# A change to a kernel

A Trainium2 kernel in Tile for eight cores. Each change is traced through the code before it is run; then its result is given, and at the end why.

## The inputs

From the reference program:

~~~python
kernel_name = 'mk_conv_seq_d1_conv_nchw256_86b073'
~~~

The reference program's inputs, by name, type and shape, before any split over the cores:

~~~text
x: bfloat16 [32, 256, 56, 56]
L0_conv_w1: bfloat16 [128, 128, 3, 3]
L0_conv_w2: bfloat16 [128, 128, 3, 3]
L0_conv_bn1_gamma: bfloat16 [128]
L0_conv_bn1_beta: bfloat16 [128]
L0_conv_bn1_mean: bfloat16 [128]
L0_conv_bn1_var: bfloat16 [128]
L0_conv_bn2_gamma: bfloat16 [128]
L0_conv_bn2_beta: bfloat16 [128]
L0_conv_bn2_mean: bfloat16 [128]
L0_conv_bn2_var: bfloat16 [128]
L0_conv_move0_bias: bfloat16 [128]
L0_conv_move1_bias: bfloat16 [128]
~~~

## The kernel

This version passes the check below.

~~~python
from concourse import mybir, bass
from concourse.libnrt import PhysicalAddress, logical_to_physical_core_id
from concourse.kernels.custom_comms.operand import get_peer_info
from concourse.masks import make_identity
BF = mybir.dt.bfloat16
F32 = mybir.dt.float32
OP = mybir.AluOpType
ACTF = mybir.ActivationFunctionType
EPS = 1e-5
NI = 4
HW = 56 * 56
CH = HW // 2
NCHUNK = 6 + 3 * NI
SLOTS = 4
ROWS = 7
G = 56 // ROWS
N = ROWS * 56
def input_shard_spec():
    return {}
def addr(arm, lg):
    return PhysicalAddress.from_phys(
        logical_to_physical_core_id(lg, arm.node_id_4), node_id=arm.node_id_4
    )
def kernel(tc, ins, outs):
    nc = tc.nc
    out = outs[0]
    x = ins["x"]
    ov = out.rearrange("(s k) (j f) h w -> k f j s (h w)", k=NI, f=4)
    pid = nc.sync.partition_id()
    root = pid == 0
    with (
        tc.sbuf_pool(name="const", bufs=1) as cst,
        tc.sbuf_pool(name="data", bufs=1) as dat,
        tc.sbuf_pool(name="work", bufs=3) as wk,
        tc.sbuf_pool(name="landp", bufs=SLOTS) as lp,
        tc.psum_pool(name="ps", bufs=5) as pp,
        tc.psum_pool(name="pss", bufs=1) as pss,
    ):
        A = [dat.tile([128, HW], BF, name=f"a{k}") for k in range(NI)]
        X2 = [[dat.tile([128, CH], BF, name=f"x2{k}{h}") for h in range(2)] for k in range(NI)]
        PU = [[dat.tile([128, CH], BF, name=f"pu{k}{h}") for h in range(2)] for k in range(NI // 2)]
        BA = [dat.tile([128, 58, 58], BF, name=f"ba{k}") for k in range(2)]
        BX = [dat.tile([128, 58, 58], BF, name=f"bx{k}") for k in range(2)]
        FA = dat.tile([128, HW], BF, name="fa")
        FX = dat.tile([128, CH], BF, name="fx")
        ident = cst.tile([128, 128], BF, name="ident")
        make_identity(nc, ident[:])
        prm = cst.tile([8, 128], BF, name="prm")
        prb = cst.tile([2, 128], BF, name="prb")
        pub = cst.tile([128, 2], BF, name="pub")
        w1r = cst.tile([128, 1152], BF, name="w1r")
        w2r = cst.tile([128, 1152], BF, name="w2r")
        xf = x.rearrange("b c h w -> b c (h w)")
        worker, feeder = pid != 0, pid == 1
        apid = nc.scalar.partition_id()
        gfeeder = nc.gpsimd.partition_id() == 1
        def own(k, lo, hi, p=pid):
            return xf[bass.ds(p * NI + k, 1), lo:hi, :].rearrange("o c f -> (o c) f")
        def half(h):
            return slice(CH * h, CH * h + CH)
        def load_pu(i, h, q=nc.sync, p=pid):
            for b in range(2):
                q.dma_start(
                    out=PU[i][h][64 * b : 64 * b + 64, :], in_=own(2 * i + b, 192, 256, p)[:, half(h)]
                )
        def load_x2(k, q=nc.sync, p=pid, **kw):
            for h in range(2):
                q.dma_start(out=X2[k][h][64:128, :], in_=own(k, 128, 192, p)[:, half(h)], **kw)
        def vec(n):
            return ins["L0_conv_" + n].rearrange("(o c) -> o c", o=1)
        bu0 = ins["L0_conv_move0_bias"].rearrange("(c o) -> c o", o=1)[64:128]
        bo1 = ins["L0_conv_move1_bias"].rearrange("(c t) -> c t", t=2)[:, 1:2]
        w2v = ins["L0_conv_w2"].rearrange("(j t) i h w -> t j (i h w)", t=2)
        def bias_pu(i, h):
            p = PU[i][h][:]
            nc.vector.tensor_scalar(p, p, pubf[:, 0:1], pubf[:, 1:2], OP.add, OP.add)
        def bias_x2(k):
            for h in range(2):
                p = X2[k][h][64:128, :]
                nc.vector.tensor_scalar(p, p, b0x, None, OP.add)
        def border(t):
            nc.vector.memset(t[:, 0:1, :], 0.0)
            nc.vector.memset(t[:, 57:58, :], 0.0)
            nc.vector.memset(t[:, 1:57, 0:1], 0.0)
            nc.vector.memset(t[:, 1:57, 57:58], 0.0)
        pubf = cst.tile([128, 2], F32, name="pubf")
        def weights(wr, permute, nm):
            wb = cst.tile([128, 9, 128], BF, name="wb")
            wT = cst.tile([128, 9, 128], BF, name=f"wT{nm}")
            if permute:
                o = wb[:].rearrange("p k (t j) -> p k t j", t=2)
                i = wr[:].rearrange("p (j t k) -> p k t j", t=2, k=9)
                for k in range(9):
                    nc.vector.tensor_scalar(o[:, k], i[:, k], 0.0, 0.5, OP.is_ge, OP.subtract)
            else:
                i = wr[:].rearrange("p (c k) -> p k c", k=9)
                nc.vector.tensor_scalar(wb[:], i, 0.0, 0.5, OP.is_ge, OP.subtract)
            pt = pss.tile([128, 2, 8, 128], BF, name="pt")
            ptf = pt[:].rearrange("p a b c -> p (a b) c")
            for k in range(9):
                nc.tensor.transpose(ptf[:, k], wb[:, k], ident[:])
            nc.vector.tensor_copy(wT[:, 0:5], ptf[:, 0:5])
            nc.scalar.copy(wT[:, 5:9], ptf[:, 5:9])
            return wT
        def binarize(dst, src, r0, r1):
            nc.vector.tensor_scalar(
                dst[:, 1 + r0 : 1 + r1, 1:57],
                src.rearrange("p (h w) -> p h w", w=56),
                0.0, 0.5, OP.is_ge, OP.subtract,
            )
        def binarize_a(k, h):
            binarize(BA[k % 2], A[k][:, half(h)], 28 * h, 28 * h + 28)
        b0x = b1e = s1 = c1 = s2 = c2 = hi1 = lo1 = w1T = w2T = None
        def conv(wT, src, g):
            ps = pp.tile([128, ROWS, 56], F32, name="ps")
            for k in range(9):
                dy, dx = divmod(k, 3)
                nc.tensor.matmul(
                    ps[:], lhsT=wT[:, k], rhs=src[:, ROWS * g + dy : ROWS * g + dy + ROWS, dx : dx + 56],
                    start=(k == 0), stop=(k == 8),
                )
            return ps
        gp = nc.gpsimd
        SYNC = mybir.DependencyInfo(mybir.DependencyClass.Sync, mybir.DependencyReason.DATA)
        def route(src, dst):
            i = get_peer_info(src, dst)
            return i.peer_pid, i.peer_routing_id, i.peer_dma_mask
        def arms():
            for arm in gp.switch_core_id(n=256):
                r = arm.logical % 8
                yield arm, r, [addr(arm, arm.logical - r + q) for q in range(8)]
        def signal(sem, local, arm, to, release):
            p, rid, mask = route(arm.pa, to)
            gp.remote_sem_update(sem, local, p, rid, mask & -mask, release=release)
        def transfer(dst, src, sem, local, arm, to):
            p, rid, mask = route(arm.pa, to)
            gp.remote_dma(dst, src, sem, local, p, rid, mask)
            return mask.bit_count()
        def top_up(sem, n):
            if n:
                gp.sem_inc(sem, n)
        slots = []
        ends = []
        def credit():
            i = len(slots)
            land = lp.tile([128, 7, CH], BF, name="land")
            cr = tc.alloc_semaphore(f"credit{i}")
            told = tc.alloc_semaphore(f"told{i}")
            slots.append((land, cr))
            ends.append((told, 7))
            now = tc.alloc_semaphore(f"now{i}")
            with tc.tile_critical(name=f"credit{i}", done={(now, 1): [land[:]]}):
                gp.clobber_nop([gp.lower_ap(land[:])])
                gp.sem_inc(now, 1)
                for arm, r, peers in arms():
                    if r == 0:
                        for q in range(1, 8):
                            signal(cr, told, arm, peers[q], [land[:]])
                    else:
                        top_up(told, 7)
        stores = []
        def store(land, parts):
            done = []
            for dst, src in parts:
                d = nc.sync.dma_start(out=dst, in_=src, cond=root)
                if len(stores) >= 2:
                    for e in stores[-2]:
                        tc.add_manual_dep(d.ins, e.ins.name, SYNC)
                done.append(d)
            stores.append(done)
        sent = [0]
        def send(tile, pieces, parts, credits=0):
            i = sent[0]
            sent[0] += 1
            while len(slots) < credits:
                credit()
            if i == len(slots):
                slots.append((lp.tile([128, 7, CH], BF, name="land"), None))
            land, cr = slots[i]
            got = tc.alloc_semaphore(f"got{i}")
            out_ = tc.alloc_semaphore(f"out{i}")
            n = len(pieces)
            ends.append((out_, 16 * n))
            issued = tc.alloc_semaphore(f"issued{i}")
            with tc.tile_critical(
                name=f"send{i}", done={(issued, 1): [land[:], tile[:]]}
            ):
                gp.clobber_nop([gp.lower_ap(land[:])])
                gp.keepalive_nop([gp.lower_ap(src) for _, _, src in pieces])
                for arm, r, peers in arms():
                    if r:
                        if cr is not None:
                            gp.wait_ge(cr, 1)
                        m = 0
                        for p0, p1, src in pieces:
                            w = src.shape[-1]
                            m += transfer(land[p0:p1, r - 1, 0:w], src, got, out_, arm, peers[0])
                        top_up(out_, 16 * n - m)
                        top_up(got, 80 * n)
                    else:
                        top_up(out_, 16 * n)
                gp.sem_inc(issued, 1)
            seen = tc.alloc_semaphore(f"seen{i}")
            with tc.tile_critical(name=f"arrived{i}", done={(seen, 1): [land[:]]}):
                nc.sync.clobber_nop([nc.sync.lower_ap(land[:])])
                nc.sync.wait_ge(got, 80 * n)
                nc.sync.sem_inc(seen, 1)
            store(land, parts(land))
        fsem = {}
        def feed(k):
            got, out_, done = (tc.alloc_semaphore(f"f{n}{k}") for n in ("got", "out", "issued"))
            fsem[k] = got, out_
            parts = [(A[k][:], FA[:])]
            parts += [(X2[k][h][64:128, :], FX[64 * h : 64 * h + 64, :]) for h in range(2)]
            with tc.tile_critical(
                name=f"feed{k}", done={(done, 1): [A[k][:], X2[k][0][:], X2[k][1][:], FA[:], FX[:]]}
            ):
                gp.clobber_nop([gp.lower_ap(d) for d, _ in parts])
                gp.keepalive_nop([gp.lower_ap(d) for _, d in parts])
                for arm, r, peers in arms():
                    if r == 1:
                        assert 48 == sum(transfer(d, f, got, out_, arm, peers[0]) for d, f in parts)
                    else:
                        top_up(out_, 48)
                    if r:
                        top_up(got, 48)
                gp.sem_inc(done, 1)
        def fed(k):
            seen = tc.alloc_semaphore(f"fed{k}")
            with tc.tile_critical(
                name=f"fed{k}", done={(seen, 1): [A[k][:], X2[k][0][:], X2[k][1][:]]}
            ):
                gp.clobber_nop([gp.lower_ap(t) for t in (A[k][:], X2[k][0][64:128, :], X2[k][1][64:128, :])])
                gp.wait_ge(fsem[k][0], 48)
                gp.sem_inc(seen, 1)
        def stage(k, q=nc.gpsimd):
            if k > 1:
                free = tc.alloc_semaphore(f"free{k}")
                with tc.tile_critical(name=f"free{k}", done={(free, 1): [FA[:], FX[:]]}):
                    gp.clobber_nop([gp.lower_ap(t[:]) for t in (FA, FX)])
                    gp.wait_ge(fsem[k - 1][1], 48)
                    gp.sem_inc(free, 1)
            c = feeder if q is nc.sync else gfeeder
            q.dma_start(out=FA[:], in_=xf[k, 0:128, :], cond=c)
            for h in range(2):
                q.dma_start(out=FX[64 * h : 64 * h + 64, :], in_=xf[k, 128:192, half(h)], cond=c)
        def load(k):
            nc.sync.dma_start(out=A[k][:], in_=own(k, 0, 128), cond=worker)
            load_x2(k, cond=worker)
        def st(dst, src):
            nc.sync.dma_start(out=dst, in_=src, cond=root)
        def send_p(i, h, c0, c1_, credits=0):
            cs = slice(CH * h + c0, CH * h + c1_)
            def parts(land):
                return [
                    (ov[2 * i + b, 3][:, 1:, cs], land[64 * b : 64 * b + 64, :, 0 : c1_ - c0])
                    for b in range(2)
                ]
            send(PU[i][h], [(0, 128, PU[i][h][:, c0:c1_])], parts, credits)
        def own_p(i, h):
            for b in range(2):
                st(ov[2 * i + b, 3][:, 0, half(h)], PU[i][h][64 * b : 64 * b + 64, :])
        def send_q(k, credits):
            def parts(land):
                return [(ov[k, 1][:, 1:, half(h)], land[64 * h : 64 * h + 64]) for h in range(2)]
            a = A[k]
            send(a, [(64 * h, 64 * h + 64, a[64:128, half(h)]) for h in range(2)], parts, credits)
            st(ov[k, 1][:, 0, :], a[64:128, :])
        def send_r(k, h, credits):
            x2 = X2[k][h]
            def parts(land):
                return [(ov[k, 2 * q][:, 1:, half(h)], land[64 * q : 64 * q + 64]) for q in range(2)]
            send(x2, [(0, 128, x2[:])], parts, credits)
            for q in range(2):
                st(ov[k, 2 * q][:, 0, half(h)], x2[64 * q : 64 * q + 64, :])
        def evict(ps, s, c):
            t = wk.tile([128, N], F32, name="t")
            nc.scalar.activation(
                t[:], ps[:].rearrange("p h w -> p (h w)"), ACTF.Identity, bias=c[:], scale=s[:]
            )
            return t
        def conv1(k, mid=None):
            a, bx = A[k], BX[k % 2]
            for g in range(G):
                cs = slice(N * g, N * g + N)
                x2 = X2[k][g // (G // 2)][:, N * (g % (G // 2)) : N * (g % (G // 2)) + N]
                t = evict(conv(w1T, BA[k % 2], g), s1, c1)
                nc.vector.tensor_tensor(a[:, cs], t[:], a[:, cs], OP.add)
                nc.vector.tensor_scalar(x2[0:64], a[0:64, cs], 1.0, -1.0, OP.min, OP.max)
                nc.vector.tensor_scalar(
                    a[64:128, cs], a[64:128, cs], hi1[64:128], lo1[64:128], OP.min, OP.max
                )
                binarize(bx, x2, ROWS * g, ROWS * g + ROWS)
                if g == G // 2 and mid:
                    mid()
        def conv2(k, credits, mid=None):
            bx = BX[k % 2]
            for g in range(G):
                x2 = X2[k][g // (G // 2)][:, N * (g % (G // 2)) : N * (g % (G // 2)) + N]
                t = evict(conv(w2T, bx, g), s2, c2)
                nc.vector.tensor_tensor(x2, t[:], x2, OP.add)
                nc.vector.tensor_scalar(x2, x2, 1.0, -1.0, OP.min, OP.max)
                if g == G // 2 - 1:
                    send_r(k, 0, credits[0])
                if g == G // 2 and mid:
                    mid()
            send_r(k, 1, credits[1])
        def prepare(k):
            for h in range(2):
                binarize_a(k, h)
            bias_x2(k)
        with tc.manual_schedule():
            load_pu(0, 0)
            for h, q in enumerate((nc.scalar, nc.gpsimd)):
                q.dma_start(out=pub[64 * h : 64 * h + 64, 0:1], in_=bu0)
                q.dma_start(out=pub[64 * h : 64 * h + 64, 1:2], in_=bo1)
            nc.sync.dma_start(
                out=w1r[:], in_=ins["L0_conv_w1"].rearrange("o i h w -> o (i h w)")
            )
            for h in range(2):
                nc.sync.dma_start(out=A[0][:, half(h)], in_=own(0, 0, 128)[:, half(h)])
            for i, n in enumerate(["move0_bias", "move1_bias"]):
                nc.scalar.dma_start(out=prb[i : i + 1, :], in_=vec(n))
            for m, base in ((1, 0), (2, 4)):
                for i, n in enumerate(["gamma", "beta", "mean", "var"]):
                    nc.gpsimd.dma_start(out=prm[base + i : base + i + 1, :], in_=vec(f"bn{m}_{n}"))
            load_pu(0, 1)
            load_x2(0, nc.scalar, apid)
            for t in range(2):
                nc.scalar.dma_start(out=w2r[64 * t : 64 * t + 64, :], in_=w2v[t])
            load_pu(1, 0)
            border(BA[0])
            nc.vector.tensor_copy(pubf[:], pub[:])
            bias_pu(0, 0)
            w1T = weights(w1r, False, "1")
            for h in range(2):
                binarize_a(0, h)
            own_p(0, 0)
            send_p(0, 0, 0, 392)
            load_pu(1, 1)
            send_p(0, 0, 392, 784)
            bias_pu(0, 1)
            stage(1, nc.sync)
            load(1)
            send_p(0, 0, 784, CH)
            load(2)
            send_p(0, 1, 0, CH)
            own_p(0, 1)
            load(3)
            pq = pss.tile([128, 6, 16], F32, name="pq")
            pr2 = prm[:].rearrange("r (j t) -> r t j", t=2)
            prb2 = prb[:].rearrange("r (j t) -> r t j", t=2)
            def columns(q, c0, rows, lo, hi):
                nc.tensor.matmul(
                    pq[0:64, q, c0 : c0 + rows], lhsT=lo, rhs=ident[0:rows, 0:rows], start=True, stop=True
                )
                nc.tensor.matmul(
                    pq[64:128, q, c0 : c0 + rows], lhsT=hi, rhs=ident[0:rows, 0:rows], start=True, stop=True
                )
            bl, bu, be, bo = prb[:, 0:64], prb[:, 64:128], prb2[:, 0], prb2[:, 1]
            for q, h in enumerate((bu, bo, bl, be)):
                columns(q, 0, 2, h, h)
            bv = cst.tile([128, 4, 2], F32, name="bv")
            nc.vector.tensor_copy(bv[:], pq[:, 0:4, 0:2])
            b0x, b1e = bv[64:128, 2, 0:1], bv[64:128, 3, 1:2]
            pq2 = pss.tile([128, 6, 16], F32, name="pq")
            pq = pq2
            columns(4, 0, 8, prm[:, 0:64], prm[:, 64:128])
            columns(5, 0, 8, pr2[:, 0], pr2[:, 1])
            pv = cst.tile([128, 2, 8], F32, name="pv")
            nc.vector.tensor_copy(pv[:], pq[:, 4:6, 0:8])
            sd = cst.tile([128, 2], F32, name="sd")
            for q in range(2):
                nc.vector.tensor_scalar(sd[:, q : q + 1], pv[:, q, 4 * q + 3 : 4 * q + 4], EPS, None, OP.add)
            nc.scalar.activation(sd[:], sd[:], ACTF.Sqrt)
            nc.vector.reciprocal(sd[:], sd[:])
            def bn_vectors(q, nm):
                inv = cst.tile([128, 1], F32, name=f"inv{nm}")
                s = cst.tile([128, 1], F32, name=f"s{nm}")
                c = cst.tile([128, 1], F32, name=f"c{nm}")
                gamma, beta, mean = (pv[:, q, 4 * q + i : 4 * q + i + 1] for i in range(3))
                nc.vector.tensor_tensor(inv[:], gamma, sd[:, q : q + 1], OP.mult)
                nc.vector.tensor_scalar(s[:], inv[:], 4.0, None, OP.mult)
                nc.vector.tensor_tensor(c[:], mean, inv[:], OP.mult)
                nc.vector.tensor_tensor(c[:], beta, c[:], OP.subtract)
                return s, c
            s1, c1 = bn_vectors(0, "1")
            s2, c2 = bn_vectors(1, "2")
            hi1 = cst.tile([128, 1], F32, name="hi1")
            lo1 = cst.tile([128, 1], F32, name="lo1")
            nc.vector.memset(hi1[0:64], 1.0)
            nc.vector.memset(lo1[0:64], -1.0)
            nc.vector.tensor_scalar(hi1[64:128], b1e, 1.0, None, OP.add)
            nc.vector.tensor_scalar(lo1[64:128], b1e, -1.0, None, OP.add)
            nc.vector.tensor_tensor(c1[64:128], c1[64:128], b1e, OP.add)
            border(BX[0])
            bias_x2(0)
            bias_pu(1, 0)
            bias_pu(1, 1)
            send_p(1, 0, 0, CH, 5)
            own_p(1, 0)
            feed(1)
            send_p(1, 1, 0, CH, 6)
            own_p(1, 1)
            border(BA[1])
            border(BX[1])
            fed(1)
            stage(2)
            conv1(0)
            w2T = weights(w2r, True, "2")
            send_q(0, 8)
            feed(2)
            conv2(0, (9, 10), lambda: prepare(1))
            fed(2)
            stage(3)
            conv1(1, lambda: prepare(2))
            send_q(1, 11)
            feed(3)
            conv1(2)
            send_q(2, 12)
            fed(3)
            conv2(1, (13, 14), lambda: prepare(3))
            conv1(3)
            send_q(3, 16)
            conv2(2, (17, 18))
            conv2(3, (18, 18))
            fin = tc.alloc_semaphore("fin")
            with tc.tile_critical(name="fin", done={(fin, 1): [FA[:], FX[:]]}):
                gp.keepalive_nop([gp.lower_ap(FA[:]), gp.lower_ap(FX[:])])
                for sem, n in ends + [(fsem[k][1], 48) for k in fsem]:
                    gp.wait_ge(sem, n)
                gp.sem_inc(fin, 1)
~~~

## The check

Each version is built for the chip and then run in the instruction-level simulator with its race detector on. The run must end, and the outputs must be finite and agree with the reference within bounds. A version can fail by a data race, a semaphore race, a deadlock, NaN or inf, wrong values, a read of memory that it has not written, or a refusal by the build. The simulator fills memory that was never written with NaN and refuses most reads of bytes that still belong to an earlier tile. Tile gives a tile its slot at its first write; tiles of one tag take their slots in the order in which the code first writes them, while other ready work may be reordered; a deadlock over slots is found when the kernel is built.

## Change 1, to the kernel above

~~~diff
--- before.py
+++ after.py
@@ -10,7 +10,7 @@
 NI = 4
 HW = 56 * 56
 CH = HW // 2
-NCHUNK = 6 + 3 * NI
+NCHUNK = 7 + 3 * NI
 SLOTS = 4
 ROWS = 7
 G = 56 // ROWS
@@ -74,31 +74,32 @@
         def bias_pu(i, h):
             p = PU[i][h][:]
             nc.vector.tensor_scalar(p, p, pubf[:, 0:1], pubf[:, 1:2], OP.add, OP.add)
-        def bias_x2(k):
-            for h in range(2):
-                p = X2[k][h][64:128, :]
-                nc.vector.tensor_scalar(p, p, b0x, None, OP.add)
+        def bias_x2(k, h):
+            p = X2[k][h][64:128, :]
+            nc.vector.tensor_scalar(p, p, b0x, None, OP.add)
         def border(t):
             nc.vector.memset(t[:, 0:1, :], 0.0)
             nc.vector.memset(t[:, 57:58, :], 0.0)
             nc.vector.memset(t[:, 1:57, 0:1], 0.0)
             nc.vector.memset(t[:, 1:57, 57:58], 0.0)
         pubf = cst.tile([128, 2], F32, name="pubf")
-        def weights(wr, permute, nm):
+        def signs1():
             wb = cst.tile([128, 9, 128], BF, name="wb")
-            wT = cst.tile([128, 9, 128], BF, name=f"wT{nm}")
-            if permute:
-                o = wb[:].rearrange("p k (t j) -> p k t j", t=2)
-                i = wr[:].rearrange("p (j t k) -> p k t j", t=2, k=9)
-                for k in range(9):
-                    nc.vector.tensor_scalar(o[:, k], i[:, k], 0.0, 0.5, OP.is_ge, OP.subtract)
-            else:
-                i = wr[:].rearrange("p (c k) -> p k c", k=9)
-                nc.vector.tensor_scalar(wb[:], i, 0.0, 0.5, OP.is_ge, OP.subtract)
+            i = w1r[:].rearrange("p (c k) -> p k c", k=9)
+            nc.vector.tensor_scalar(wb[:], i, 0.0, 0.5, OP.is_ge, OP.subtract)
+            return wb
+        def signs2(wb, k):
+            o = wb[:].rearrange("p k (t j) -> p k t j", t=2)
+            i = w2r[:].rearrange("p (j t k) -> p k t j", t=2, k=9)
+            nc.vector.tensor_scalar(o[:, k], i[:, k], 0.0, 0.5, OP.is_ge, OP.subtract)
+        def turn(wb):
             pt = pss.tile([128, 2, 8, 128], BF, name="pt")
             ptf = pt[:].rearrange("p a b c -> p (a b) c")
             for k in range(9):
                 nc.tensor.transpose(ptf[:, k], wb[:, k], ident[:])
+            return ptf
+        def copy_out(ptf, nm):
+            wT = cst.tile([128, 9, 128], BF, name=f"wT{nm}")
             nc.vector.tensor_copy(wT[:, 0:5], ptf[:, 0:5])
             nc.scalar.copy(wT[:, 5:9], ptf[:, 5:9])
             return wT
@@ -140,15 +141,16 @@
             if n:
                 gp.sem_inc(sem, n)
         slots = []
-        ends = []
+        told, outs_, now, issued, seen = (
+            tc.alloc_semaphore(n) for n in ("told", "out", "now", "issued", "seen")
+        )
+        ends = {told: 0, outs_: 0}
         def credit():
             i = len(slots)
             land = lp.tile([128, 7, CH], BF, name="land")
             cr = tc.alloc_semaphore(f"credit{i}")
-            told = tc.alloc_semaphore(f"told{i}")
             slots.append((land, cr))
-            ends.append((told, 7))
-            now = tc.alloc_semaphore(f"now{i}")
+            ends[told] += 7
             with tc.tile_critical(name=f"credit{i}", done={(now, 1): [land[:]]}):
                 gp.clobber_nop([gp.lower_ap(land[:])])
                 gp.sem_inc(now, 1)
@@ -178,10 +180,9 @@
                 slots.append((lp.tile([128, 7, CH], BF, name="land"), None))
             land, cr = slots[i]
             got = tc.alloc_semaphore(f"got{i}")
-            out_ = tc.alloc_semaphore(f"out{i}")
+            out_ = outs_
             n = len(pieces)
-            ends.append((out_, 16 * n))
-            issued = tc.alloc_semaphore(f"issued{i}")
+            ends[out_] += 16 * n
             with tc.tile_critical(
                 name=f"send{i}", done={(issued, 1): [land[:], tile[:]]}
             ):
@@ -200,7 +201,6 @@
                     else:
                         top_up(out_, 16 * n)
                 gp.sem_inc(issued, 1)
-            seen = tc.alloc_semaphore(f"seen{i}")
             with tc.tile_critical(name=f"arrived{i}", done={(seen, 1): [land[:]]}):
                 nc.sync.clobber_nop([nc.sync.lower_ap(land[:])])
                 nc.sync.wait_ge(got, 80 * n)
@@ -226,13 +226,13 @@
                         top_up(got, 48)
                 gp.sem_inc(done, 1)
         def fed(k):
-            seen = tc.alloc_semaphore(f"fed{k}")
+            met = tc.alloc_semaphore(f"fed{k}")
             with tc.tile_critical(
-                name=f"fed{k}", done={(seen, 1): [A[k][:], X2[k][0][:], X2[k][1][:]]}
+                name=f"fed{k}", done={(met, 1): [A[k][:], X2[k][0][:], X2[k][1][:]]}
             ):
                 gp.clobber_nop([gp.lower_ap(t) for t in (A[k][:], X2[k][0][64:128, :], X2[k][1][64:128, :])])
                 gp.wait_ge(fsem[k][0], 48)
-                gp.sem_inc(seen, 1)
+                gp.sem_inc(met, 1)
         def stage(k, q=nc.gpsimd):
             if k > 1:
                 free = tc.alloc_semaphore(f"free{k}")
@@ -279,21 +279,22 @@
                 t[:], ps[:].rearrange("p h w -> p (h w)"), ACTF.Identity, bias=c[:], scale=s[:]
             )
             return t
-        def conv1(k, mid=None):
+        def conv1(k, hook=None, ready=()):
             a, bx = A[k], BX[k % 2]
+            ready = list(ready)
             for g in range(G):
                 cs = slice(N * g, N * g + N)
                 x2 = X2[k][g // (G // 2)][:, N * (g % (G // 2)) : N * (g % (G // 2)) + N]
-                t = evict(conv(w1T, BA[k % 2], g), s1, c1)
+                t = evict(ready.pop(0) if ready else conv(w1T, BA[k % 2], g), s1, c1)
                 nc.vector.tensor_tensor(a[:, cs], t[:], a[:, cs], OP.add)
                 nc.vector.tensor_scalar(x2[0:64], a[0:64, cs], 1.0, -1.0, OP.min, OP.max)
                 nc.vector.tensor_scalar(
                     a[64:128, cs], a[64:128, cs], hi1[64:128], lo1[64:128], OP.min, OP.max
                 )
                 binarize(bx, x2, ROWS * g, ROWS * g + ROWS)
-                if g == G // 2 and mid:
-                    mid()
-        def conv2(k, credits, mid=None):
+                if hook:
+                    hook(g)
+        def conv2(k, credits, hook=None):
             bx = BX[k % 2]
             for g in range(G):
                 x2 = X2[k][g // (G // 2)][:, N * (g % (G // 2)) : N * (g % (G // 2)) + N]
@@ -302,13 +303,9 @@
                 nc.vector.tensor_scalar(x2, x2, 1.0, -1.0, OP.min, OP.max)
                 if g == G // 2 - 1:
                     send_r(k, 0, credits[0])
-                if g == G // 2 and mid:
-                    mid()
+                if hook:
+                    hook(g)
             send_r(k, 1, credits[1])
-        def prepare(k):
-            for h in range(2):
-                binarize_a(k, h)
-            bias_x2(k)
         with tc.manual_schedule():
             load_pu(0, 0)
             for h, q in enumerate((nc.scalar, nc.gpsimd)):
@@ -324,17 +321,18 @@
             for m, base in ((1, 0), (2, 4)):
                 for i, n in enumerate(["gamma", "beta", "mean", "var"]):
                     nc.gpsimd.dma_start(out=prm[base + i : base + i + 1, :], in_=vec(f"bn{m}_{n}"))
-            load_pu(0, 1)
-            load_x2(0, nc.scalar, apid)
-            for t in range(2):
-                nc.scalar.dma_start(out=w2r[64 * t : 64 * t + 64, :], in_=w2v[t])
+            load_pu(0, 1, nc.scalar, apid)
             load_pu(1, 0)
             border(BA[0])
             nc.vector.tensor_copy(pubf[:], pub[:])
             bias_pu(0, 0)
-            w1T = weights(w1r, False, "1")
-            for h in range(2):
-                binarize_a(0, h)
+            wb1 = signs1()
+            binarize_a(0, 0)
+            w1T = copy_out(turn(wb1), "1")
+            binarize_a(0, 1)
+            load_x2(0, nc.scalar, apid)
+            for t in range(2):
+                nc.scalar.dma_start(out=w2r[64 * t : 64 * t + 64, :], in_=w2v[t])
             own_p(0, 0)
             send_p(0, 0, 0, 392)
             load_pu(1, 1)
@@ -344,9 +342,10 @@
             load(1)
             send_p(0, 0, 784, CH)
             load(2)
-            send_p(0, 1, 0, CH)
+            send_p(0, 1, 0, 784)
             own_p(0, 1)
             load(3)
+            first = [conv(w1T, BA[0], g) for g in range(2)]
             pq = pss.tile([128, 6, 16], F32, name="pq")
             pr2 = prm[:].rearrange("r (j t) -> r t j", t=2)
             prb2 = prb[:].rearrange("r (j t) -> r t j", t=2)
@@ -394,39 +393,54 @@
             nc.vector.tensor_scalar(lo1[64:128], b1e, -1.0, None, OP.add)
             nc.vector.tensor_tensor(c1[64:128], c1[64:128], b1e, OP.add)
             border(BX[0])
-            bias_x2(0)
+            for h in range(2):
+                bias_x2(0, h)
+            send_p(0, 1, 784, CH, 5)
             bias_pu(1, 0)
-            bias_pu(1, 1)
-            send_p(1, 0, 0, CH, 5)
+            send_p(1, 0, 0, CH, 6)
             own_p(1, 0)
             feed(1)
-            send_p(1, 1, 0, CH, 6)
-            own_p(1, 1)
-            border(BA[1])
-            border(BX[1])
-            fed(1)
-            stage(2)
-            conv1(0)
-            w2T = weights(w2r, True, "2")
-            send_q(0, 8)
+            wb2 = cst.tile([128, 9, 128], BF, name="wb2")
+            def first_hook(g):
+                if g == 1:
+                    bias_pu(1, 1)
+                    send_p(1, 1, 0, CH, 7)
+                    own_p(1, 1)
+                    fed(1)
+                    stage(2)
+                if g == 2:
+                    border(BA[1])
+                    border(BX[1])
+                for k in range(2 * g, min(2 * g + 2, 9)):
+                    signs2(wb2, k)
+            def prepare(k):
+                def hook(g):
+                    if g in (2, 4):
+                        binarize_a(k, g // 2 - 1)
+                    if g in (5, 6):
+                        bias_x2(k, g - 5)
+                return hook
+            conv1(0, first_hook, first)
+            w2T = copy_out(turn(wb2), "2")
+            send_q(0, 9)
             feed(2)
-            conv2(0, (9, 10), lambda: prepare(1))
+            conv2(0, (10, 11), prepare(1))
             fed(2)
             stage(3)
-            conv1(1, lambda: prepare(2))
-            send_q(1, 11)
+            conv1(1, prepare(2))
+            send_q(1, 12)
             feed(3)
             conv1(2)
-            send_q(2, 12)
+            send_q(2, 13)
             fed(3)
-            conv2(1, (13, 14), lambda: prepare(3))
+            conv2(1, (14, 15), prepare(3))
             conv1(3)
-            send_q(3, 16)
-            conv2(2, (17, 18))
-            conv2(3, (18, 18))
+            send_q(3, 17)
+            conv2(2, (18, 19))
+            conv2(3, (19, 19))
             fin = tc.alloc_semaphore("fin")
             with tc.tile_critical(name="fin", done={(fin, 1): [FA[:], FX[:]]}):
                 gp.keepalive_nop([gp.lower_ap(FA[:]), gp.lower_ap(FX[:])])
-                for sem, n in ends + [(fsem[k][1], 48) for k in fsem]:
+                for sem, n in [*ends.items()] + [(fsem[k][1], 48) for k in fsem]:
                     gp.wait_ge(sem, n)
                 gp.sem_inc(fin, 1)
~~~

### Trace

1. The diff, in order.
   - `NCHUNK` goes from 6 to 7 plus 3*NI, giving 19. No printed line reads it.
   - `bias_x2(k, h)` does one half of `X2[k]` per call.
   - `weights` is split into `signs1` (`wb`), `signs2(wb, k)`, `turn` (PSUM tag `pt`) and `copy_out` (`wT1`, `wT2`).
   - `told`, `outs_`, `now`, `issued`, `seen` become one semaphore each; `ends` becomes a dict of totals; `fed` renames its local to `met`.
   - `conv1` takes `hook` and `ready`; `conv2` takes `hook`; `prepare` is rebuilt as a hook.
   - `load_pu(0, 1)` moves to the scalar queue with `apid`; `load_x2(0)` and the `w2r` loads move later on that queue.
   - `send_p(0, 1, ...)` is split at 784; credits rise by one; `first` issues two convolutions early (PSUM tag `ps`).
   - `wb2` is new; `first_hook` holds the last P send, `fed(1)`, `stage(2)`, two borders and the w2 signs.

2. Sends counted by hand. `send_p(0,0)` three times gives i=0,1,2, and `send_p(0,1,0,784)` is i=3. Each finds `i == len(slots)` and makes an uncredited landing tile, filling `SLOTS`=4. `send_p(0,1,784,CH,5)` is i=4: one `credit()` makes slot 4, which takes the buffer of slot 0. Then i=5 with 6 and i=6 with 7. `send_q(0,9)` is i=7 and makes slots 7 and 8. R sends are i=8,9 with 10,11; Q1 is i=10 with 12; Q2 is i=11 with 13; R1 is i=12,13 with 14,15; Q3 is i=14 with 17; R2 is i=15,16 with 18,19; R3 is i=17,18 with 19. Total 19.

3. Does any credit ask for a buffer whose send has not yet been written in the code? At i=7, slot 8 needs slot 4, sent earlier. At i=14 slots 15 and 16 need 11 and 12, sent. At i=15 slot 17 needs 13; at i=16 slot 18 needs 14. Every previous tenant has its send, arrival and store before the credit. The slot cycle closes.

4. Split P send: the first piece reads `PU[0][1][:, 0:784]`, the second `784:1568`. `parts` uses `cs` of 1568+0..784 and 1568+784..1568, and reads `land[..., 0:784]`, exactly the width transferred. `bias_pu(0, 1)` stays ahead of both, and `own_p(0, 1)` only reads. No unwritten landing bytes are stored.

5. The shared totals. `ends[told] += 7` runs per credit: slots 4 through 18 give 15 credits and 105. On core 0 seven `signal` calls contribute each time; elsewhere `top_up(told, 7)` does. `ends[out_] += 16 * n` sums 15 single-piece sends and four Q sends of two pieces: 23*16 = 368. Workers get m from the transfers plus 16n-m; core 0 gets `top_up(out_, 16 * n)`. The Trainium skill warns that DMAs sharing a semaphore can fill an intermediate count for one another. Here the only waits on these two are in `fin`, for the full totals, where every increment is needed. `got`, which has intermediate meaning, remains one per send. Dict keys need hashable semaphores; the `done` keys already contain them inside tuples.

6. `now`, `issued` and `seen` are also shared, while `done={(now, 1): ...}`, `(issued, 1)` and `(seen, 1)` keep the value 1. Is 1 an absolute level, or the number of increments made by that section? Each section increments exactly once: `gp.sem_inc(now, 1)`, `gp.sem_inc(issued, 1)`, `nc.sync.sem_inc(seen, 1)`. If it is absolute, a later wait for one of these values could be met on the old count. If it is a contribution, the builder accumulates 1, 2, ..., 19 for `issued` and `seen`, and 1, 2, ..., 15 for `now`. The implementing lines are not printed, so the printed code cannot settle this. What is visible is that each of the three has one incrementing engine, GpSimd or Sync, with its sections in one program order, so cumulative waits would be met only by the intended increments. This remains the main risk.

7. Weights. `signs1` writes all of `wb` from `w1r`; `turn` transposes nine blocks into `pt`; `copy_out` copies 0:5 and 5:9. For w2, `range(2*g, min(2*g+2, 9))` gives 0,1; 2,3; 4,5; 6,7; 8; then empty. All nine blocks of `wb2` are written during g=0..4, and `turn(wb2)` follows `conv1(0)`. `w2r` is loaded on the scalar queue before these reads. Operands keep their previous dtype and memory.

8. PSUM: `ps` takes 1568 bytes, one bank, five buffers; `pt` takes 4096 bytes, two banks; `pq` one. The total is still eight. Could `first` starve? It holds two of five; `conv1(0)` pops both at g=0,1 and allocates from g=2. PE does the two convolutions before the parameter columns, and those columns need only `pq`. `s1` and `c1` are set before the first `evict`. No slot cycle arises.

9. What do the early convolutions read? Group 1 reads padded rows 7 to 15. `border(BA[0])` and `binarize_a(0, 0)` cover padded rows 0 to 28 there, and `w1T` exists. The bytes are written. `binarize_a(0, 1)` also precedes.

10. SBUF grows by `wb2`, 9*128*2 = 2304 bytes. Data 99040, landing 87808, work 4704, large constants with `wb2` 14592: together 206144, with about a dozen small tiles beyond. The usable space is about 208 KiB, leaving about 6,700 bytes before the small tiles, which at 128 bytes each take under 2 KiB. That comes near the limit, so the small ones matter: `pub`, `pubf`, `bv`, `pv`, `sd`, two each of `inv`, `s`, `c`, plus `hi1` and `lo1` are 13, or 1664 bytes at 128. Remaining: about 5,000. It fits unless `make_identity` keeps a large tile, whose lines are not printed.

11. Hooks. `fed(1)` runs in `conv1(0)` at g=1, before any read of `A[1]`. Borders of `BA[1]` and `BX[1]` come at g=2, before `prepare(1)` at g=2..6 of `conv2(0)`. `prepare` binarizes halves 0 and 1 at g=2,4 and biases halves 0 and 1 at g=5,6, all before the next `conv1`. `prepare(2)` writes `BA[0]` while `conv1(1)` reads `BA[1]`; `prepare(3)` writes `BA[1]` after `conv1(1)`. `fed(2)` and `fed(3)` precede their hooks.

12. Cross-core order on GpSimd. Core 1 reaches `feed(1)` after sends 4 and 5, which wait for credits 4 and 5. Core 0 gives these once stores of slots 0 and 1 finish, needing only earlier sends. Core 0 then reaches `fed(1)` after credit 6 and send 6. Core 1 has already issued `feed(1)` before its own send 6, so no circular wait. `stage(2)` waits on `fsem[1]`, issued earlier; `stage(3)` likewise on `fsem[2]`.

13. `load_pu(0, 1, nc.scalar, apid)` passes the scalar engine's own partition id, matching the queue. It is a plain copy, which the Trainium skill allows from ACT by HWDGE. The later `load_x2(0)` on ACT waits behind `copy_out`'s copy, whose data come from w1 and `ident`. `bias_x2(0, h)` for both halves comes after `b0x` is set and before `conv1(0)`.

14. Weighing: indices, credits, PSUM, space and initialisation close. The riskiest access is the one ordered by the reused `(seen, 1)` from the second send on, though each `store(land, parts(land))` also stands on `nc.sync` behind that engine's own `wait_ge(got, 80 * n)`. What supports it is the single `sem_inc(seen, 1)` per section on one engine, if `done` counts contributions; the hand-kept totals in `ends` beside an unchanged 1 fit that reading. Should it be absolute, a data race is the failure to expect, if any. The forecast is a pass, with that reservation.

Verdict before the run: it passes the check (chance of passing: 70 in 100).

### Result

The version passed the check.

## Why change 1 passed

A near version failed with a data race:

~~~text
concourse.bass_interp.WorkerRaceCondition: Worker process crashed during simulation: 2 (exit code 1), 3 (exit code 1), 4 (exit code 1), 5 (exit code 1), 6 (exit code 1), 8 (exit code 1)
Worker 2 raised bass_rust.RaceCondition: Single-core race (core 1)
WRITE(pu11_129) without proper synchronization with prior op READ(pu11_129) that updates out to 112, but this WRITE only waited on out >= 0. The prior op reads the source of core 1's remote-DMA group 9: 0 of 1 directions arrived. The prior op is SDMA packets on hostgen queue block 1 (after this core's REBASE #1) engines 0,1,2,3,4,5,6,7,8,9,10,11,12,13,14,15 (#9 on engine 0).
[cut]
~~~

From that version to this one:

~~~diff
--- before.py
+++ after.py
@@ -405,4 +405,8 @@
                 if g == 1:
                     bias_pu(1, 1)
+                    send_p(1, 1, 0, CH, 7)
+                    own_p(1, 1)
+                    fed(1)
+                    stage(2)
                 if g == 2:
                     border(BA[1])
@@ -417,8 +421,4 @@
                         bias_x2(k, g - 5)
                 return hook
-            send_p(1, 1, 0, CH, 7)
-            own_p(1, 1)
-            fed(1)
-            stage(2)
             conv1(0, first_hook, first)
             w2T = copy_out(turn(wb2), "2")
~~~

The place where this could most easily break is `PU[1][1]`. `bias_pu(1, 1)` rewrites that tile in place, and `send_p(1, 1, 0, CH, 7)` makes it the source of a remote DMA to core 0. In the passing version the bias comes first: inside `first_hook`, at g == 1, `bias_pu(1, 1)` is followed by `send_p(1, 1, 0, CH, 7)`, `own_p(1, 1)`, `fed(1)` and `stage(2)`. In the code the only later touch of `PU[1][1]` is then the read in `own_p`.

In the near version the four calls stood before `conv1(0, first_hook, first)`, while `bias_pu(1, 1)` was still in the hook. The send was therefore traced before the bias. The message names exactly this: a WRITE to `pu11_129` against a READ that is the source of a remote DMA and "updates out to 112", while the write "only waited on out >= 0".

The rule comes from the code and the message. `done={(issued, 1): [land[:], tile[:]]}` releases the source once the section has issued its transfers. Their completion counts on `out_`, awaited only in `fin`, so a write to a source after its send that waits only for `issued` is unordered. Single-piece sends count 16 each: 7*16 = 112, the send with i=6.

The starting kernel also biased before sending, with `bias_pu(1, 1)` ahead of both sends of that group.

On a chip. No chip run of this version is shown, and a pass in the simulator leaves that open.

The trace in hindsight. The forecast was right. The trace did not decide the point that mattered: step 11 looked at `fed(1)`, borders and `prepare` in the hook but not at the order of `bias_pu(1, 1)` and `send_p(1, 1, ...)`, and step 14 named `(seen, 1)` as the riskiest access instead. Step 5 noted that `out_` is awaited only in `fin`, without following it to a later write of a source.

Its totals recount: 19 sends, 15 credits and 105, 23 pieces and 368. 

The result settles that the shared `now`, `issued` and `seen` with 1 build and run without a reported race here, and that SBUF fits. Step 6 rested on unprinted builder lines, and step 10 on the unprinted `make_identity`.

To carry over. When calls move into or out of a hook, check for each send source that every in-place write comes before the send in the code, because here the section's `done` marks issue and the completion count is awaited only at the end.
